# A change to a kernel

A Trainium2 kernel in Tile. Each change is traced through the code before it is run; then its result is given, and at the end why.

## The inputs

From the reference program:

~~~python
kernel_name = 'mk_gnn_preln_d1_gnn_r8_e49cb8'
_drawn_inputs = setup_inputs
def setup_inputs(seed: int=0):
    np.random.seed(seed)
    _w = jnp.asarray
    def _rec_inputs():
        import jax
        import jax.numpy as jnp
        _gk = jax.random.key(seed)
        x = -0.0003713 + 1 * jax.random.normal(jax.random.fold_in(_gk, 1), (6250, 256), jnp.float32)
        src = jax.random.randint(jax.random.fold_in(_gk, 2), (100000,), 0, 6250, jnp.int32)
        dst = jax.random.randint(jax.random.fold_in(_gk, 3), (100000,), 0, 6250, jnp.int32)
        _o = jnp.argsort(dst, stable=True)
        src = src[_o]
        dst = dst[_o]
        return (x, src, dst)
    x, src, dst = _rec_inputs()
    def _L0_gnn_setup():
        import jax, jax.numpy as jnp
        import numpy as np
        N = 6250
        E = 100000
        C = 256
        NOUT = 64
        NL = 4
        def _glorot(key, shape):
            fan_in, fan_out = (shape[-2], shape[-1])
            lim = np.sqrt(6.0 / (fan_in + fan_out)).astype(np.float32)
            return jax.random.uniform(key, shape, jnp.float32, -lim, lim)
        key = jax.random.key(seed)
        ks = jax.random.split(key, 16)
        inp = {'x': jax.random.normal(ks[0], (N, C), jnp.float32), 'src': jax.random.randint(ks[1], (E,), 0, N, jnp.int32), 'dst': jax.random.randint(ks[2], (E,), 0, N, jnp.int32), 'W1s': _glorot(ks[3], (NL - 1, C, C)), 'b1s': jax.random.normal(ks[4], (NL - 1, C), jnp.float32) * 0.01, 'W2s': _glorot(ks[5], (NL - 1, C, C)), 'b2s': jax.random.normal(ks[6], (NL - 1, C), jnp.float32) * 0.01, 'W3s': _glorot(ks[7], (NL - 1, C, C)), 'b3s': jax.random.normal(ks[8], (NL - 1, C), jnp.float32) * 0.01, 'cW1': _glorot(ks[9], (C, C)), 'cb1': jax.random.normal(ks[10], (C,), jnp.float32) * 0.01, 'cW2': _glorot(ks[11], (C, NOUT)), 'cb2': jax.random.normal(ks[12], (NOUT,), jnp.float32) * 0.01, 'cW3': _glorot(ks[13], (NOUT, C)), 'cb3': jax.random.normal(ks[14], (C,), jnp.float32) * 0.01}
        return inp
    _L0_gnn_all = _L0_gnn_setup()
    _L0_gnn_in = {k: v for k, v in _L0_gnn_all.items() if k in ('W1s', 'b1s', 'W2s', 'b2s', 'W3s', 'b3s', 'cW1', 'cb1', 'cW2', 'cb2', 'cW3', 'cb3')}
    del _L0_gnn_all
    return {'x': x, 'src': src, 'dst': dst, 'L0_gnn_W1s': _L0_gnn_in['W1s'], 'L0_gnn_b1s': _L0_gnn_in['b1s'], 'L0_gnn_W2s': _L0_gnn_in['W2s'], 'L0_gnn_b2s': _L0_gnn_in['b2s'], 'L0_gnn_W3s': _L0_gnn_in['W3s'], 'L0_gnn_b3s': _L0_gnn_in['b3s'], 'L0_gnn_cW1': _L0_gnn_in['cW1'], 'L0_gnn_cb1': _L0_gnn_in['cb1'], 'L0_gnn_cW2': _L0_gnn_in['cW2'], 'L0_gnn_cb2': _L0_gnn_in['cb2'], 'L0_gnn_cW3': _L0_gnn_in['cW3'], 'L0_gnn_cb3': _L0_gnn_in['cb3']}
def setup_inputs(seed=0):
    import zlib
    import numpy as np
    out = dict(_drawn_inputs(seed))
    spreads = {}
    factors = {'x': 36.531,
     'L0_gnn_b1s': 64.0,
     'L0_gnn_b2s': 39.015,
     'L0_gnn_b3s': 29.823,
     'L0_gnn_cb1': 200.0,
     'L0_gnn_cb2': 200.0,
     'L0_gnn_cb3': 200.0}
    for name, (base, spread) in spreads.items():
        noise = np.random.default_rng([zlib.crc32(name.encode()), seed]).standard_normal(out[name].shape)
        drawn = base * np.exp(spread * noise) if base else spread * noise
        out[name] = jnp.asarray(drawn.astype(out[name].dtype))
    for name, factor in factors.items():
        out[name] = (out[name] * factor).astype(out[name].dtype)
    return out
~~~

## The kernel

This version passes the check below. Parts that the changes do not touch are left out, as marked.

~~~python
from contextlib import ExitStack
import concourse.bass as bass
import concourse.tile as tile
from concourse import mybir
from concourse.masks import make_identity
from concourse._compat import with_exitstack
F32 = mybir.dt.float32
I32 = mybir.dt.int32
U8 = mybir.dt.uint8
F32R = mybir.dt.float32r
BF16 = mybir.dt.bfloat16
AF = mybir.ActivationFunctionType
OP = mybir.AluOpType
PSUM = bass.MemoryType.PSUM
DRAM = bass.MemoryType.DRAM
P = 128
# ... lines 17 to 36 left out
):
    nc = tc.nc
    N, C = x.shape
    (E,) = src.shape
    NLAYER = W1s.shape[0]
    NOUT = cW2.shape[1]
    EPS = 1e-5
    KC = C // P
# ... lines 45 to 51 left out
    AHEAD = 8
    GN = 4
    groups = [(t, min(GN, NT - t)) for t in range(0, NT, GN)]
    const = ctx.enter_context(tc.tile_pool(name="const", bufs=1))
    dram = ctx.enter_context(tc.tile_pool(name="dram", bufs=1, space=DRAM))
# ... lines 57 to 69 left out
    slots = dram.tile([P * NSLOT, 1], I32, name="slots")
    tables = [dram.tile([N + 1, C], F32, name=f"table{l}") for l in range(NLAYER + 1)]
    for tb in tables:
        nc.scalar.dma_start(out=tb[N:N + 1, :], in_=zrow)
    def rows_io(ap, t0, n, sb, load):
        whole = n if t0 + n < NT or LAST == P else n - 1
        if whole:
            d = ap[t0 * P:(t0 + whole) * P, :].rearrange("(t p) c -> p t c", p=P)
            s = sb[:, :whole, :]
            nc.sync.dma_start(out=s if load else d, in_=d if load else s)
        if whole < n:
            d = ap[(t0 + whole) * P:N, :]
            s = sb[:LAST, whole, :]
            nc.sync.dma_start(out=s if load else d, in_=d if load else s)
    def load_x(pool, t0, n):
        xt = pool.tile([P, GN, C], F32, name="xt", bufs=3)
# ... lines 86 to 90 left out
    def norm_relu(pool):
        for t0, n in groups:
            xt = load_x(pool, t0, n)
# ... lines 94 to 107 left out
    with tc.tile_pool(name="prep", bufs=1) as prep, tc.tile_pool(
        name="norm", bufs=2
    ) as norm, tc.tile_pool(
        name="prep_ps", bufs=2, space=PSUM
    ) as pps, tc.tile_pool(name="prep_ps1", bufs=1, space=PSUM) as pps1:
# ... lines 113 to 146 left out
        before = prep.tile([P, P], F32, name="before")
        nc.vector.tensor_scalar(before, before_i, 0.0, None, op0=OP.is_gt)
# ... lines 149 to 161 left out
        tiles = prep.tile([P, NB], F32, name="tiles")
# ... lines 163 to 169 left out
        nc.tensor.matmul(prior, before, cnt, start=True, stop=True)
# ... lines 171 to 184 left out
        for s in range(0, NSLOT, 512):
            w = min(512, NSLOT - s)
            row = pps1.tile([1, 512], F32, name="row")
# ... lines 188 to 197 left out
        slot = prep.tile([P, EC], I32, name="slot")
# ... lines 199 to 201 left out
        nc.vector.tensor_scalar(slot, slot, 7, None, op0=OP.arith_shift_right)
        addr = prep.tile([P, EC], I32, name="addr")
        nc.vector.scalar_tensor_tensor(addr, lane, float(NSLOT), slot, op0=OP.mult, op1=OP.add)
        scatters = []
        for c in range(EC):
            st = nc.gpsimd.indirect_dma_start(
                out=slots[:, :],
                out_offset=bass.IndirectOffsetOnAxis(ap=addr[:, c:c + 1], axis=0),
# ... lines 210 to 216 left out
        held = prep.tile([P, NSLOT], I32, name="held")
# ... lines 218 to 224 left out
        nc.vector.tensor_scalar(idx, held, 7, None, op0=OP.arith_shift_right)
# ... lines 226 to 228 left out
    wpool = ctx.enter_context(tc.tile_pool(name="weights", bufs=1))
# ... lines 230 to 247 left out
    for l in range(NLAYER):
        layers.append((
# ... lines 250 to 253 left out
    cw3 = wpool.tile([NOUT, C], F32, name="cw3")
    nc.scalar.dma_start(out=cw3, in_=cW3)
    head = (load_w("cw1", cW1), load_b("cb1", cb1), load_w("cw2", cW2), load_b("cb2", cb2),
            cw3, load_bcast("cb3", cb3))
    work = ctx.enter_context(tc.tile_pool(name="work", bufs=2))
    gath = ctx.enter_context(tc.tile_pool(name="gath", bufs=24))
    hots = ctx.enter_context(tc.tile_pool(name="hots", bufs=AHEAD + 4))
    ps_e = ctx.enter_context(tc.tile_pool(name="ps_e", bufs=3, space=PSUM))
    ps_m = ctx.enter_context(tc.tile_pool(name="ps_m", bufs=5, space=PSUM))
    def aggregate(table):
        rows, hot, at = {}, {}, {}
        def ready(j):
            rows[j] = gath.tile([P, C], F32, name="rows")
            nc.gpsimd.indirect_dma_start(
                out=rows[j], out_offset=None, in_=table[:, :],
                in_offset=bass.IndirectOffsetOnAxis(ap=idx[:, j:j + 1], axis=0),
            )
            hot[j] = hots.tile([P, P], F32, name="hot")
            nc.vector.tensor_scalar(hot[j], iota_lo, lo[:, j:j + 1], None, op0=OP.is_equal)
        with tc.manual_schedule(engines={mybir.EngineType.DVE}):
            for j in range(AHEAD):
                ready(j)
            for j in range(NTILE):
# ... lines 277 to 281 left out
                if j + AHEAD < NTILE:
                    ready(j + AHEAD)
                sums = ps_e.tile([P, C], F32, name="sums")
                nc.tensor.matmul(sums, hot.pop(j), rows.pop(j), start=True, stop=True)
                dest = acc[:, bass.ds(at[j % GR], C)]
                nc.vector.tensor_tensor(dest, dest, sums, OP.add)
    def dense(hin, k, w, b, m, width, name):
        mc = -(-m // P)
        mp = min(m, P)
        ht = work.tile([P, KC, GN * P], F32, name=name)
# ... lines 292 to 298 left out
    def mlp(weights, mid, table):
        w1, b1, w2, b2, w3, b3 = weights
        for t0, n in groups:
            width = n * P
            ht = work.tile([P, KC, GN * P], F32, name="ht")
# ... lines 304 to 311 left out
            if table is None:
                xt = load_x(work, t0, n)
                nc.gpsimd.tensor_tensor(xt[:, :n, :], xt[:, :n, :],
                                        b3[:, None, :].to_broadcast([P, n, C]), OP.add)
                o = work.tile([P, GN, C], F32, name="o")
            for i in range(0, n, 2):
                m = min(2, n - i)
                ps = ps_m.tile([P, 2, C], F32, name="ps")
                for q in range(m):
                    cols = slice((i + q) * P, (i + q + 1) * P)
                    if table is None:
                        nc.tensor.matmul(ps[:, q, :], h2[:mid, 0, cols], w3, start=True, stop=True)
                    else:
                        for c in range(KC):
                            nc.tensor.matmul(ps[:, q, :], h2[:, c, cols], w3[:, c, :],
                                             start=(c == 0), stop=(c == KC - 1))
                if table is None:
                    nc.vector.tensor_tensor(o[:, i:i + m, :], ps[:, :m, :], xt[:, i:i + m, :], OP.add)
                else:
                    nc.vector.tensor_tensor(acc3[:, t0 + i:t0 + i + m, :], ps[:, :m, :],
                                            b3[:, None, :].to_broadcast([P, m, C]), OP.add)
            if table is None:
                rows_io(out, t0, n, o, False)
            else:
                rows_io(table, t0, n, acc3[:, t0:t0 + n, :], False)
    for l in range(NLAYER):
        aggregate(tables[l])
        mlp(layers[l], C, tables[l + 1])
    aggregate(tables[NLAYER])
    mlp(head, NOUT, None)
@with_exitstack
def sorted_edges(
    ctx: ExitStack,
# ... lines 345 to 359 left out
    cW3: bass.AP,
    cb3: bass.AP,
    out: bass.AP,
):
    nc = tc.nc
    N, C = x.shape
    (E,) = src.shape
    NLAYER = W1s.shape[0]
    NOUT = cW2.shape[1]
    EPS = 1e-5
    KC = C // P
    NT = -(-N // P)
    LAST = N - (NT - 1) * P
# ... lines 373 to 376 left out
    W = 512
    AHEAD = 3
    BATCH = 4
    Q = P // 4
    TS = 9
    T = 2 * TS
    CUT = (3, 5)
    ROUNDS = [(3, 3), (4, 4), (0, 5), (1, 6), (2, 7), (None, 8)]
# ... lines 385 to 392 left out
    assert gone[-2] == panels[-1] and sorted(
        b + i for b, n in gone[:-2] + gone[-1:] + panels for i in range(n)) == list(range(NT))
    NQ = len(gone)
    PW = 4 * T
    left = [T * sum(n for _, n in gone[:q]) for q in range(NQ + 1)]
    const = ctx.enter_context(tc.tile_pool(name="const", bufs=1))
    dram = ctx.enter_context(tc.tile_pool(name="dram", bufs=1, space=DRAM))
    ps_g = ctx.enter_context(tc.tile_pool(name="ps_g", bufs=1, space=PSUM))
    ps_m = ctx.enter_context(tc.tile_pool(name="ps_m", bufs=2, space=PSUM))
    XY = const.tile([P, NT, 2 * C], F32R, name="XY")
    ident = const.tile([P, P], F32, name="ident")
    clT = const.tile([P, 2, GSUB, NSUB - S0], BF16, name="clT")
    cT, loT = clT[:, 0], clT[:, 1]
    idx = const.tile([P, left[NQ]], I32, name="idx")
    rel = const.tile([P, left[NQ]], F32, name="rel")
    colf = const.tile([P, P], F32, name="colf")
    cols = const.tile([P, HW], BF16, name="cols")
# ... lines 410 to 415 stand in the diff
        whole = n if t0 + n < NT or LAST == P else n - 1
        if whole:
            d = ap[t0 * P:(t0 + whole) * P, :].rearrange("(t p) c -> p t c", p=P)
            s = sb[:, :whole, :]
            nc.sync.dma_start(out=s if load else d, in_=d if load else s)
        if whole < n:
            for r0, r1 in ((0, LAST // 16 * 16), (LAST // 16 * 16, LAST)):
                d = ap[(t0 + whole) * P + r0:(t0 + whole) * P + r1, :]
                s = sb[r0:r1, whole, :]
                nc.sync.dma_start(out=s if load else d, in_=d if load else s)
# ... lines 426 to 430 left out
    def load_biases(pool):
        R = 3 * NLAYER + 2
        rows = pool.tile([R, C], F32, name="brows", bufs=1)
        nc.gpsimd.memset(rows, 0.0)
        r = 0
        for ap in (b1s, cb1, b2s, b3s, cb2):
            n, c = ap.shape if len(ap.shape) == 2 else (1, ap.shape[0])
            nc.scalar.dma_start(out=rows[r:r + n, :c], in_=ap if len(ap.shape) == 2
# ... lines 439 to 441 left out
        def turn():
            ps = ps_m.tile([P, W], F32, name="ps")
            for k in range(KC):
                nc.tensor.transpose(ps[:, k * R:(k + 1) * R], rows[:, k * P:(k + 1) * P],
                                    ident[:R, :R])
            nc.scalar.copy(bias, ps[:, :KC * R].rearrange("p (k r) -> p k r", k=KC))
        n = NLAYER + 1
        return turn, ([bias[:, :, l] for l in range(n)],
                      [bias[:, :, n + l] for l in range(NLAYER)] + [bias[:, :, R - 1]],
                      [bias[:, :, n + NLAYER + l] for l in range(NLAYER)])
    def fused(pool, w3_aps, w1_aps):
        loaded = []
        def load(l):
            if l < NLAYER:
                loaded.append((load_w("w3", w3_aps[l], pool, nc.scalar, bufs=2),
# ... lines 457 to 459 left out
        yield
        for l in range(NLAYER):
            w3, w1 = loaded[l]
            w3t = pool.tile([P, KC, C], F32, name="w3t", bufs=1)
            for k in range(KC):
                ps = ps_m.tile([P, W], F32, name="ps")
                for i in range(KC):
                    nc.tensor.transpose(ps[:, i * P:(i + 1) * P], w3[:, i, k * P:(k + 1) * P],
                                        ident)
                nc.scalar.copy(w3t[:, k, :], ps[:, :C])
            b3b = pool.tile([P, KC, P], F32, name="b3b", bufs=1)
            nc.gpsimd.tensor_copy(b3b, b3[l][:, :, None].to_broadcast([P, KC, P]))
            yield
            w = pool.tile([P, KC + 1, C], F32, name="w31", bufs=1)
            for i in range(KC + 1):
                ps = ps_m.tile([P, W], F32, name="ps")
                for k in range(KC):
                    left = w3t[:, k, i * P:(i + 1) * P] if i < KC else b3b[:, k, :]
                    nc.tensor.matmul(ps[:, :C], left, w1[:, k, :], start=(k == 0),
                                     stop=(k == KC - 1))
                nc.scalar.copy(w[:, i, :], ps[:, :C])
            nc.sync.dma_start(out=w31d[l], in_=w.rearrange("p k c -> p (k c)"))
            load(l + 2)
            yield
    split_e = dram.tile([E + P, 2], F32, name="split_e")
    def look(pool):
# ... lines 486 to 502 left out
        yield
# ... lines 504 to 511 left out
        nc.gpsimd.tensor_scalar(edge, edge, 0.5, None, op0=OP.add)
# ... lines 513 to 516 left out
        for h in range(2):
# ... lines 518 to 521 left out
            nc.vector.tensor_scalar(junk[:NSUB, e0:e1], ps[:NSUB, :e1 - e0], low[:NSUB, 0:1], None,
                                    op0=OP.is_lt, op1=OP.add, accum_out=half[:NSUB, h:h + 1])
        at = pool.tile([P, 1], F32, name="at_f", bufs=1)
        nc.vector.tensor_tensor(at[:NSUB], half[:NSUB, 0:1], half[:NSUB, 1:2], OP.add)
        nc.vector.tensor_scalar(at[:NSUB], at[:NSUB], -1.0, float(P), op0=OP.add, op1=OP.mult)
# ... lines 527 to 537 left out
        nc.vector.scalar_tensor_tensor(two[:U, :, 0], low4[:U], 1.0, hi4[:U],
                                       op0=OP.add, op1=OP.add)
        nc.scalar.copy(two[:U, :, 1], lane[:U])
# ... lines 541 to 546 left out
        nc.gpsimd.indirect_dma_start(
            out=near_i[:NSUB, :], out_offset=None, in_=dst.rearrange("(o e) -> o e", o=1),
# ... lines 549 to 554 left out
        yield
        place_i = pool.tile([P, NQ, PW], I32, name="hi", bufs=1)
        for q, (b, _) in enumerate(gone):
# ... lines 558 to 561 left out
        yield
        near = pool.tile([P, NEAR], F32, name="near", bufs=1)
        nc.vector.tensor_scalar(near[:NSUB], near_i[:NSUB], low[:NSUB, 0:1], None, op0=OP.subtract)
# ... lines 565 to 569 left out
        def windows(q0, q1):
            nc.vector.tensor_scalar(starts[:, q0:q1], less[:NSUB, q0:q1], at[:NSUB, 0:1], 2.0,
                                    op0=OP.add, op1=OP.mult)
            for q in range(q0, q1):
                nc.gpsimd.indirect_dma_start(
                    out=wds[:NSUB, q, :, :].rearrange("p e t -> p (e t)"), out_offset=None,
# ... lines 576 to 579 left out
        for q0, q1, a0, a1 in ((0, 4, 11, 13), (4, 8, 13, 15), (8, 11, 15, 17)):
# ... lines 581 to 583 left out
            for q in range(q0, q1):
                nc.vector.tensor_scalar(junk[:NSUB], near[:NSUB], float(GD * q), None,
                                        op0=OP.is_lt, op1=OP.add, accum_out=less[:NSUB, q:q + 1])
# ... lines 587 to 599 left out
        some = pool.tile([P, NQ, PW], F32, name="rel", bufs=1)
# ... lines 601 to 626 left out
        for q, (_, n) in enumerate(gone):
            for w, e in ((gd, dst), (gs, src)):
                nc.gpsimd.indirect_dma_start(
                    out=w[:n * T, q, :], out_offset=None, in_=e.rearrange("(o e) -> o e", o=1),
                    in_offset=bass.IndirectOffsetOnAxis(ap=from_i[:n * T, q:q + 1], axis=1),
                )
        yield
        H = GSUB // 4
        for q0 in range(0, GSUB, H):
# ... lines 636 to 640 left out
            for t, o in ((r, cT), (wds[:, q0:q0 + H, :, 1], loT)):
# ... lines 642 to 645 left out
                nc.scalar.copy(o[:, q0:q0 + H, :],
                               ps[:, :H * NSUB].rearrange("p (q s) -> p q s", q=H)[:, :, S0:])
            yield
        fd = pool.tile([P, NQ, P], F32, name="wds", bufs=1)
        fs = pool.tile([P, NQ, P], F32, name="near", bufs=1)
        for q, (_, n) in enumerate(gone):
            nc.vector.tensor_scalar(fd[:n * T, q, :], gd[:n * T, q, :], base[:n * T, q:q + 1], None,
                                    op0=OP.subtract)
            nc.vector.scalar_tensor_tensor(fd[:n * T, q, :], colf[:n * T], skip[:n * T, q:q + 1],
                                           fd[:n * T, q, :], op0=OP.is_ge, op1=OP.mult)
            nc.scalar.copy(fs[:n * T, q, :], gs[:n * T, q, :])
        for t, o in ((fd, rel), (fs, idx)):
            ps = ps_m.tile([P, W], F32, name="ps")
            for q, (_, n) in enumerate(gone):
                nc.tensor.transpose(ps[:, left[q]:left[q + 1]], t[:n * T, q, :],
                                    ident[:n * T, :n * T])
            if o is rel:
                nc.vector.tensor_scalar(o, ps[:, :left[NQ]], -1.0, None, op0=OP.add)
            else:
                nc.vector.tensor_copy(o, ps[:, :left[NQ]])
        yield
# ... lines 667 to 673 left out
        nc.vector.tensor_scalar(size[:NSUB, 0:1], less[:NSUB, GSUB:], less[:NSUB, 0:1],
                                float(TS * P), op0=OP.subtract, op1=OP.is_gt)
        nc.vector.tensor_scalar(size[:NSUB, 1:2], less[:NSUB, Q // GD:Q // GD + 1],
                                less[:NSUB, 0:1], float(CUT[1] * P), op0=OP.subtract, op1=OP.is_gt)
        nc.vector.tensor_scalar(size[:NSUB, 2:3], less[:NSUB, Q // GD:Q // GD + 1],
                                less[:NSUB, 0:1], float(CUT[0] * P), op0=OP.subtract, op1=OP.is_lt)
# ... lines 680 to 684 left out
        nc.vector.tensor_reduce(total, bad[:1, :4], axis=mybir.AxisListType.X, op=OP.add)
        nc.vector.tensor_scalar(good, total, 0.0, None, op0=OP.is_equal)
        yield
    def normed(pool, ps_t, ps_z):
# ... lines 689 to 695 left out
        def load(t0):
# ... lines 697 to 700 left out
            rows_io(x, t0, n, xs[t0], True)
# ... lines 702 to 721 left out
        def turn(s):
            n = pairs[s][1]
            hs = h.pop(s)
# ... lines 725 to 730 left out
            nc.scalar.copy(ht[s][:, :, :n * P],
                           pt.rearrange("p (c n) -> p c n", c=KC)[:, :, :n * P])
        def times(s):
            n = pairs[s][1]
            t = ht.pop(s)
# ... lines 736 to 740 left out
        def high(s):
            i0, n = pairs[s]
            v = zp[s][:, :n * C].rearrange("p (i c) -> p i c", c=C)
            nc.scalar.copy(XY[:, i0:i0 + n, :C], v)
            zs[s] = pool.tile([P, 2, C], F32, name="zs", bufs=3)
            nc.scalar.copy(zs[s][:, :n, :], v)
        def low(s):
            i0, n = pairs[s]
            nc.vector.tensor_tensor(XY[:, i0:i0 + n, C:],
                                    zp.pop(s)[:, :n * C].rearrange("p (i c) -> p i c", c=C),
                                    XY[:, i0:i0 + n, :C].bitcast(F32), OP.subtract)
        def keep(s):
            i0, n = pairs[s]
            rows_io(tables[0], i0, n, zs.pop(s), False)
        for t0 in range(0, 4 * G, G):
            load(t0)
        yield
        for s in range(G):
            moments(s)
        yield
        for s in range(len(pairs) + 5):
            for lag, f in ((3, high), (0, scale), (1, turn), (2, times), (-G, moments), (3, low),
                           (5, keep)):
                if 0 <= s - lag < len(pairs) and (f is not moments or s - lag >= G):
                    f(s - lag)
            if s % (G // 2) == G // 2 - 1 and (s + 1) * 2 + 3 * G < NT:
                load((s + 1) * 2 + 3 * G)
            yield
    with tc.manual_schedule():
        with tc.tile_pool(name="prep", bufs=2) as prep, tc.tile_pool(
            name="ps_t", bufs=2, space=PSUM
        ) as ps_t, tc.tile_pool(name="ps_z", bufs=2, space=PSUM) as ps_z:
            looked = look(prep)
            next(looked)
            rows = normed(prep, ps_t, ps_z)
            next(rows)
# ... lines 777 to 779 left out
            ahead_w = fused(prep, [W3s[l] for l in range(NLAYER)],
                            [W1s[l + 1] for l in range(NLAYER - 1)] + [cW1])
            next(ahead_w)
            next(looked)
# ... lines 784 to 786 left out
            next(looked)
            next(rows)
# ... lines 789 to 791 left out
            for i, _ in enumerate(rows):
                if i < 3 or i % 2 == 0:
                    next(looked, None)
            for _ in looked:
                pass
        work = ctx.enter_context(tc.tile_pool(name="work", bufs=1))
        mat = {}
        weights = {}
        def load_weights(l):
            w2 = load_w("w2", W2s[l] if l < NLAYER else cW2, work, nc.sync)
            if l < NLAYER:
# ... lines 803 to 811 stand in the diff
            weights[l] = w2, w3
        batches = [(p, s, q0) for p, (b0, n) in enumerate(panels)
                   for s in range(2 * b0, 2 * (b0 + n)) for q0 in range(0, GSUB, BATCH)]
        hot = {}
        pairs = {}
        def pair(hots, k):
            if k < len(batches):
                s = batches[k][1]
                pairs[s] = hots.tile([P, 2, GSUB, 2], BF16, name="pairs", bufs=3)
                nc.scalar.copy(pairs[s], clT[:, :, :, s - S0, None].to_broadcast([P, 2, GSUB, 2]))
# ... lines 822 to 827 left out
        def low_hot(hots, k):
            if k < len(batches):
                p, s, q0 = batches[k]
                lo = hots.tile([P, BATCH, P], BF16, name="lo", bufs=2)
                one_hot(lo, lanes, pairs[s][:, 1, q0:q0 + BATCH, :], P)
                hot[k] = [lo]
        def high_hot(hots, k):
            if k < len(batches):
                p, s, q0 = batches[k]
                hi = hots.tile([P, BATCH, HW], BF16, name="hi", bufs=2)
                one_hot(hi, cols, pairs[s][:, 0, q0:q0 + BATCH, :], HW)
                hot[k].append(hi)
        def build(hots, ats, ps_b):
            each = GSUB // BATCH
            pair(hots, 0)
            low_hot(hots, 0)
            high_hot(hots, 0)
            step = 0
            for k, (p, s, q0) in enumerate(batches):
                i, half = divmod(s - 2 * panels[p][0], 2)
                if half == 0 and q0 == 0:
                    at = ats.tile([P, NT, P], U8, name="at", bufs=2)
                lo, hi = hot.pop(k)
                if q0 == 0:
                    pair(hots, k + each)
                for q in range(0, BATCH, 2):
                    if q == 0:
                        low_hot(hots, k + 1)
                    elif q == 2:
                        high_hot(hots, k + 1)
# ... lines 858 to 864 left out
                    step += 1
                    if step % 4:
                        nc.scalar.copy(o, v)
                    else:
                        nc.vector.tensor_copy(o, v)
                    if half and q0 + q + 2 == GSUB:
                        own = at[:, panels[p][0] + i, :]
                        nc.vector.tensor_tensor(own, own, ident, OP.add)
                        nc.sync.dma_start(out=mats[p][:, i, :], in_=at.rearrange("p h d -> p (h d)"))
                    yield
        CH = 7
        def fetch(l, p):
            n = panels[p][1]
            c = len(mat.setdefault((l, p), [])) * P
            at = chunks.tile([P, 4, CH * P], U8, name="at", bufs=4)
            nc.sync.dma_start(out=at[:, :n, :], in_=mats[p][:, :, c:c + CH * P])
            mat[l, p].extend(at[:, :n, j * P:(j + 1) * P] for j in range(CH))
        due, now, free = [], [0], [0]
        def later(n, fn):
            due.append((now[0] + n, fn))
        def tick():
            now[0] += 1
            run = [f for t, f in due if t <= now[0]]
            due[:] = [(t, f) for t, f in due if t > now[0]]
            for f in run:
                f()
        used, kept, wanted, lent = set(), set(), [], [0]
        BACK = 3
        def split(j, m, z):
# ... lines 894 to 899 stand in the diff
                bring()
        def bring():
            while wanted and lent[0] < BACK:
                l, j = wanted.pop(0)
                lent[0] += 1
                z = work.tile([P, 1, C], F32, name="back", bufs=BACK)
                if j == NT - 1 and LAST < P:
                    nc.vector.memset(z, 0.0)
                rows_io(tables[l + 1], j, 1, z, True)
                def back(j=j, z=z):
                    split(j, 1, z)
                    later(1, given)
                later(5, back)
# ... lines 913 to 915 left out
        def mlp(l, b0, n, h1, hurry):
            w = n * P
            end = l == NLAYER
            mid = NOUT if end else C
            mp = min(mid, P)
            start = max(now[0] + 2 - hurry, free[0])
            free[0] = start + (5 + (n + 1) // 2 if hurry else 8)
            h2 = []
            def second(i):
                if i == 0:
                    h2.append(work.tile([P, KC, W], F32, name="h2"))
                ps = ps_m.tile([P, W], F32, name="ps")
                for c in range(KC):
                    nc.tensor.matmul(ps[:mp, :w], weights[l][0][:, c, i * P:i * P + mp],
                                     h1[:, c, :w], start=(c == 0), stop=(c == KC - 1))
                later(2, lambda: nc.scalar.activation(h2[0][:mp, i, :w], ps[:mp, :w], AF.Relu,
                                                      bias=b2[l][:mp, i:i + 1]))
            def third(i):
# ... lines 934 to 940 stand in the diff
                    nc.vector.tensor_tensor(xt[:, :m, :], xt[:, :m, :],
                                            w3[1][:, None, :].to_broadcast([P, m, C]), OP.add)
                ps = ps_m.tile([P, W], F32, name="ps")
                for q in range(m):
                    nodes = slice((i + q) * P, (i + q + 1) * P)
                    o = ps[:, q * C:(q + 1) * C]
                    if end:
                        nc.tensor.matmul(o, h2[0][:mp, 0, nodes], w3[0], start=True, stop=True)
                    else:
                        for c in range(KC):
                            nc.tensor.matmul(o, h2[0][:, c, nodes], w3[:, c, :],
# ... lines 952 to 958 stand in the diff
                z = work.tile([P, 2, C], F32, name="zz", bufs=3)
# ... lines 960 to 967 stand in the diff
                    else:
                        for j in blocks:
                            reload(l, j)
                    if sum(1 for k, _ in kept if k == l) == NT:
                        layers[l + 1].begin(now[0])
                        later(1, lambda: load_weights(l + 1))
                later(3 - hurry, store)
            def at(t, fn):
                due.append((t, fn))
            for i in range(-(-mid // P)):
                at(start + i, lambda i=i: second(i))
            for i in range(0, n, 2):
                at(start + 5 - hurry + i // 2, lambda i=i: third(i))
        class Gathered:
            def __init__(self, l):
# ... lines 983 to 985 left out
                self.blocks = [(b, n, i, left[q] + i * T)
                               for q, (b, n) in enumerate(gone) for i in range(n)
                               if l == 0 or (b, n) != panels[-1]]
                self.own = {}
                self.visits = [(g, rounds) for g in range(len(self.blocks)) for rounds in VISITS[l > 0]]
                self.n = len(self.visits)
                self.rows = {}
                self.upto = [0]
                for _, rounds in self.visits:
                    self.upto.append(self.upto[-1] + 2 * len(self.tiles(rounds)))
            @staticmethod
            def tiles(rounds):
                return sorted({k for r in rounds for k in ROUNDS[r] if k is not None})
            def begin(self, t):
                self.first = when[t] + LEAD
                self.pace = (when[self.end] - self.first) / (self.upto[-1] - self.upto[1])
            def send(self, upto):
                while self.sent < min(upto, self.n):
                    g, rounds = self.visits[self.sent]
                    if rounds[0] == 0:
                        b, _, i, _ = self.blocks[g]
                        z = work.tile([P, 1, C], F32, name="own", bufs=3)
                        if b + i == NT - 1 and LAST < P:
                            nc.vector.memset(z, 0.0)
                        rows_io(tables[self.l], b + i, 1, z, True)
# ... lines 1011 to 1021 stand in the diff
            def advance(self):
                if self.first is None:
                    return
                self.send(self.done + ahead[self.l > 0])
                while self.done < self.n and when[min(now[0], len(units))] >= self.first + (
                        self.upto[self.done + 1] - self.upto[1]) * self.pace:
                    self.add()
                    self.send(self.done + ahead[self.l > 0])
            def one_hots(self, v):
                g, rounds = self.visits[v]
# ... lines 1032 to 1038 stand in the diff
                            nc.vector.tensor_tensor(
                                hot[:, i, :, :],
                                colf[:, None, i * Q:(i + 1) * Q].to_broadcast([P, 2, Q]),
                                rel[:, o + k:o + k + TS + 1:TS, None].to_broadcast([P, 2, Q]),
                                OP.is_equal)
            def add(self):
                v = self.done
                g, rounds = self.visits[v]
                b, n, i, _ = self.blocks[g]
                if rounds[0] == 0:
                    self.sums = ps_g.tile([P, W], F32, name="sums")
                if v == 0:
                    self.one_hots(0)
                end = rounds[-1] == len(ROUNDS) - 1
# ... lines 1053 to 1063 stand in the diff
                if end:
# ... lines 1065 to 1071 stand in the diff
                def turn():
                    if g % 2 == 0:
                        self.pt = ps_g.tile([P, KC, 2 * P], F32, name="pt")
                    i = g % 2
                    for c in range(KC):
                        nc.tensor.transpose(self.pt[:, c, i * P:(i + 1) * P],
# ... lines 1078 to 1085 left out
                later(2 if b == gone[-1][0] else 3, turn)
        EARLY = 8
        PRE = (GSUB * panels[0][1] + EARLY) // 2
        last = [len(panels) - 1 - (l == 0) for l in range(NLAYER + 1)]
        units = [(0, -1, j) for j in range(PRE)] + [
            (l, p, j) for l in range(NLAYER + 1) for p in range(last[l] + 1) for j in range(NT)]
        ahead = [2, 3]
        LEAD, TAIL = 75, 8
        ends = [PRE + NT * sum(k + 1 for k in last[:l + 1]) for l in range(NLAYER + 1)]
        when = [0.0]
        for l, p, _ in units:
            beside = panels[p + 1][1] / 3 if l == 0 and p >= 0 else 0
            when.append(when[-1] + (panels[p][1] + 2 + beside if p >= 0 else 7))
        VISITS = [[[0, 1, 2], [3, 4, 5]], [[0, 1, 2], [3, 4, 5]]]
        layers = [Gathered(l) for l in range(NLAYER + 1)]
        ready, ring = [PRE], {}
        def prepare(u):
            while ready[0] < min(u, len(units)):
                l, p, j = units[ready[0]]
                if l and late is None:
                    return
                if j % CH == 0:
                    while len(mat.get((l, p), ())) < min(NT, j + 3 * CH):
# ... lines 1109 to 1112 left out
                a = rings.tile([P, W], F32R, name="a")
                o = a[:, :n * P].rearrange("p (i d) -> p i d", i=n)
                if l == 0 or j % 2 == 0:
                    nc.scalar.copy(o, mat[l, p][j])
# ... lines 1117 to 1120 left out
        def product(l, p, ps_a, beside):
            b0, n = panels[p]
            w = n * P
            agg = [ps_a.tile([P, W], F32, name="agg") for _ in range(KC)]
            for j in range(NT):
# ... lines 1126 to 1128 left out
                prepare(u + 1 + AHEAD)
                if beside is not None:
                    goal = goals[u - PRE]
                    while built[0] < goal:
                        next(beside)
                        built[0] += 1
                a = ring.pop(u)
# ... lines 1136 to 1141 left out
                if p == last[l]:
                    used.add((l, j))
                    reload(l, j)
            h1 = work.tile([P, KC, W], F32, name="h1", bufs=2)
            hurry = p == last[l]
            for c in range(KC):
                if hurry and c:
                    nc.vector.tensor_scalar(h1[:, c, :w], agg[c][:, :w], b1[l][:, c:c + 1], 0.0,
                                            op0=OP.add, op1=OP.max)
# ... lines 1151 to 1153 left out
            mlp(l, b0, n, h1, hurry)
# ... lines 1155 to 1157 left out
        for l, p, j in units[PRE:PRE + NT * (last[0] + 1)]:
            need = GSUB * sum(n for _, n in panels[:p + 1])
            front = (GSUB * panels[p + 1][1]) * min(j + 1, NT - 2 * CH - 3) // (NT - 2 * CH - 3)
            even = GSUB * panels[0][1] + EARLY + (
                total - GSUB * panels[0][1] - EARLY) * (p * NT + j + 1) // ((last[0] + 1) * NT - 2)
            goals.append(min(total, max(need + front, even)))
        late = None
        chunks = ctx.enter_context(tc.tile_pool(name="chunks", bufs=1))
# ... lines 1166 to 1172 stand in the diff
            layers[0].begin(0)
            layers[0].send(ahead[0])
            beside = build(hots, ats, ps_b)
            while now[0] < PRE:
                for _ in range(2):
                    next(beside)
                    built[0] += 1
                tick()
                layers[0].advance()
                if built[0] == GSUB * panels[0][1]:
                    for _ in range(3):
                        fetch(0, 0)
            for p in range(last[0] + 1):
# ... lines 1186 to 1193 stand in the diff
                product(l, p, ps_a, None)
        while due:
            tick()
            layers[NLAYER].advance()
@with_exitstack
def kernel_body(
    ctx: ExitStack,
# ... lines 1201 to 1214 left out
    cW3: bass.AP,
    cb3: bass.AP,
    out: bass.AP,
):
    nc = tc.nc
    keep = ctx.enter_context(tc.tile_pool(name="keep", bufs=1))
    good = keep.tile([1, 1], I32, name="good")
    rest = (x, src, dst, W1s, b1s, W2s, b2s, W3s, b3s, cW1, cb1, cW2, cb2, cW3, cb3, out)
# ... lines 1223 to 1230 left out
def kernel(**inputs):
# ... lines 1232 to 1236 left out
    for name in _INS:
        a = _np.ascontiguousarray(inputs[name])
        arrays[f"in_{name}_dram"] = a
        args.append(nc.dram_tensor(f"in_{name}_dram", a.shape, mybir.dt.from_np(a.dtype), kind="ExternalInput").ap())
    shape, dtype = _OUT
    args.append(nc.dram_tensor("out_0_dram", shape, mybir.dt.from_np(_np.dtype(dtype)), kind="ExternalOutput").ap())
# ... lines 1243 to 1246 left out
~~~

## The check

Each version is built for the chip and then run in the instruction-level simulator with its race detector on. The run must end, and the outputs must be finite and agree with the reference within bounds. A version can fail by a data race, a semaphore race, a deadlock, NaN or inf, wrong values, a read of memory that it has not written, or a refusal by the build. The simulator fills memory that was never written with NaN and refuses most reads of bytes that still belong to an earlier tile. Tile gives a tile its slot at its first write; tiles of one tag take their slots in the order in which the code first writes them, while other ready work may be reordered; a deadlock over slots is found when the kernel is built.

## Change 1, to the kernel above

~~~diff
--- before.py
+++ after.py
@@ -410,6 +410,7 @@
     lanes = const.tile([P, P], BF16, name="lanes")
     eps = const.tile([P, 1], F32, name="eps")
     tables = [dram.tile([N, C], F32, name=f"table{l}") for l in range(NLAYER + 1)]
+    thirds = [dram.tile([N, 3 * C], BF16, name=f"thirds{l}") for l in range(1, NLAYER + 1)]
     w31d = [dram.tile([P, (KC + 1) * C], F32, name=f"w31_{l}") for l in range(NLAYER)]
     mats = [dram.tile([P, n, NT * P], U8, name=f"mat{p}") for p, (_, n) in enumerate(panels)]
     def rows_io(ap, t0, n, sb, load):
@@ -803,9 +804,9 @@
                 w3 = work.tile([P, KC + 1, C], F32, name="w3")
                 nc.sync.dma_start(out=w3.rearrange("p k c -> p (k c)"), in_=w31d[l])
             else:
-                w3 = late.tile([NOUT, C], F32, name="cw3", bufs=1)
-                nc.sync.dma_start(out=w3, in_=cW3)
-                row = late.tile([P, C], F32, name="cb3r", bufs=1)
+                w3 = work.tile([P, KC + 1, C], F32, name="w3")
+                nc.sync.dma_start(out=w3[:NOUT, 0, :], in_=cW3)
+                w3, row = w3[:NOUT, 0, :], w3[:, 1, :]
                 nc.sync.dma_start(out=row, in_=bass.AP(tensor=cb3.tensor, offset=cb3.offset,
                                                        ap=[[0, P], [1, C]]))
                 w3 = (w3, row)
@@ -894,6 +895,22 @@
             nc.scalar.copy(XY[:, j:j + m, :C], z[:, :m, :])
             later(1, lambda: nc.vector.tensor_tensor(XY[:, j:j + m, C:], z[:, :m, :],
                                                      XY[:, j:j + m, :C].bitcast(F32), OP.subtract))
+        def in_thirds(l, j, z, lag):
+            tri = work.tile([P, 1, 3 * C], BF16, name="tri", bufs=2)
+            left = work.tile([P, C], F32, name="left", bufs=1)
+            t = [tri[:, 0, i * C:(i + 1) * C] for i in range(3)]
+            steps = [
+                lambda: nc.scalar.copy(t[0], z),
+                lambda: nc.vector.tensor_tensor(left, z, t[0], OP.subtract),
+                lambda: nc.scalar.copy(t[1], left),
+                lambda: (nc.vector.tensor_tensor(t[2], left, t[1], OP.subtract),
+                         rows_io(thirds[l - 1], j, 1, tri, False)),
+            ]
+            for i, step in enumerate(steps):
+                if lag is None:
+                    step()
+                else:
+                    later(lag + i, step)
         def reload(l, j):
             if (l, j) in used and (l, j) in kept and l < NLAYER:
                 wanted.append((l, j))
@@ -934,7 +951,7 @@
                 m = min(2, n - i)
                 w3 = weights[l][1]
                 if end:
-                    xt = late.tile([P, 2, C], F32, name="xt", bufs=3)
+                    xt = late.tile([P, 2, C], F32, name="xt", bufs=2)
                     if b0 + i + m == NT and LAST < P:
                         nc.vector.memset(xt[:, m - 1, :], 0.0)
                     rows_io(x, b0 + i, m, xt, True)
@@ -952,7 +969,7 @@
                                              start=(c == 0), stop=(c == KC - 1))
                 v = ps[:, :m * C].rearrange("p (q c) -> p q c", c=C)
                 if end:
-                    z = late.tile([P, 2, C], F32, name="z", bufs=2)
+                    z = work.tile([P, 2, C], F32, name="zz", bufs=3)
                     later(2, lambda: nc.vector.tensor_tensor(z[:, :m, :], v, xt[:, :m, :], OP.add))
                     later(4, lambda: rows_io(out, b0 + i, m, z, False))
                     return
@@ -960,8 +977,11 @@
                 later(2, lambda: nc.vector.tensor_tensor(
                     z[:, :m, :], v, w3[:, KC:, :].to_broadcast([P, m, C]), OP.add))
                 def store():
+                    blocks = range(b0 + i, b0 + i + m)
+                    for j in blocks:
+                        in_thirds(l + 1, j, z[:, j - b0 - i, :],
+                                  None if hurry else 2 * (j - b0 - i) + 1)
                     rows_io(tables[l + 1], b0 + i, m, z, False)
-                    blocks = range(b0 + i, b0 + i + m)
                     kept.update((l, j) for j in blocks)
                     if all((l, j) in used for j in blocks):
                         split(b0 + i, m, z)
@@ -1011,11 +1031,15 @@
                         self.own[g] = z
                     for k in self.tiles(rounds):
                         for h in range(2):
-                            t = gath.tile([P, C], F32, name="rows")
+                            if self.l:
+                                t = gath.tile([P, 3 * C], BF16, name="rows")
+                            else:
+                                t = gath.tile([P, C], F32, name="rows")
                             self.rows[g, h, k] = t
                             o = self.blocks[g][3] + h * TS + k
                             nc.gpsimd.indirect_dma_start(
-                                out=t, out_offset=None, in_=tables[self.l][:, :],
+                                out=t, out_offset=None,
+                                in_=thirds[self.l - 1][:, :] if self.l else tables[0][:, :],
                                 in_offset=bass.IndirectOffsetOnAxis(ap=idx[:, o:o + 1], axis=0),
                             )
                     self.sent += 1
@@ -1032,7 +1056,7 @@
                 o = self.blocks[g][3]
                 self.hots = {}
                 for r in rounds:
-                    hot = work.tile([P, 2, 2, Q], F32, name="hot", bufs=6)
+                    hot = gath.tile([P, 2, 2, Q], BF16 if self.l else F32, name="hot", bufs=6)
                     for i, k in enumerate(ROUNDS[r]):
                         if k is not None:
                             self.hots[r, i] = hot[:, i, :, :]
@@ -1053,11 +1077,19 @@
                 for r in rounds:
                     for h in range(2):
                         for m, k in enumerate(ROUNDS[r]):
-                            if k is not None:
-                                nc.tensor.matmul(
-                                    self.sums[(2 * h + m) * Q:(2 * h + m + 1) * Q, :C],
-                                    self.hots[r, m][:, h, :], self.rows[g, h, k], start=(r == 0),
-                                    stop=(r == (len(ROUNDS) - 2 if m == 0 else len(ROUNDS) - 1)))
+                            if k is None:
+                                continue
+                            o = self.sums[(2 * h + m) * Q:(2 * h + m + 1) * Q, :]
+                            t = self.rows[g, h, k]
+                            stop = r == (len(ROUNDS) - 2 if m == 0 else len(ROUNDS) - 1)
+                            if self.l:
+                                nc.tensor.matmul(o, self.hots[r, m][:, h, :], t[:, :2 * C],
+                                                 start=(r == 0), stop=False)
+                                nc.tensor.matmul(o[:, :C], self.hots[r, m][:, h, :], t[:, 2 * C:],
+                                                 start=False, stop=stop)
+                            else:
+                                nc.tensor.matmul(o[:, :C], self.hots[r, m][:, h, :], t,
+                                                 start=(r == 0), stop=stop)
                 self.done += 1
                 if self.done < self.n:
                     self.one_hots(self.done)
@@ -1065,7 +1097,11 @@
                     self.finish(b, n, i, self.sums, self.own.pop(g))
             def finish(self, b, n, g, sums, own):
                 u = work.tile([P, C], F32, name="u", bufs=1)
-                later(1, lambda: nc.vector.tensor_tensor(u, sums[:, :C], own[:, 0, :], OP.add))
+                def gather_up():
+                    nc.vector.tensor_tensor(u, sums[:, :C], own[:, 0, :], OP.add)
+                    if self.l:
+                        nc.vector.tensor_tensor(u, sums[:, C:], u, OP.add)
+                later(1, gather_up)
                 if g == 0:
                     self.h1 = work.tile([P, KC, W], F32, name="h1", bufs=2)
                 h1 = self.h1
@@ -1166,7 +1202,7 @@
         with tc.tile_pool(name="hots", bufs=1) as hots, tc.tile_pool(
             name="ats", bufs=1
         ) as ats, tc.tile_pool(name="rings", bufs=AHEAD + 2) as rings, tc.tile_pool(
-            name="gath", bufs=24
+            name="gath", bufs=21
         ) as gath, tc.tile_pool(
             name="ps_a", bufs=2, space=PSUM
         ) as ps_a, tc.tile_pool(name="ps_b", bufs=2, space=PSUM) as ps_b:
@@ -1186,8 +1222,8 @@
                 product(0, p, ps_a, beside)
             assert next(beside, None) is None and built[0] == total
         late = ctx.enter_context(tc.tile_pool(name="late", bufs=1))
-        rings = ctx.enter_context(tc.tile_pool(name="rings2", bufs=AHEAD + 4))
-        gath = ctx.enter_context(tc.tile_pool(name="gath2", bufs=26))
+        rings = ctx.enter_context(tc.tile_pool(name="rings2", bufs=AHEAD + 3))
+        gath = ctx.enter_context(tc.tile_pool(name="gath2", bufs=22))
         ps_a = ctx.enter_context(tc.tile_pool(name="ps_a2", bufs=4, space=PSUM))
         for l in range(1, NLAYER + 1):
             for p in range(last[l] + 1):
~~~

### Trace

1. Hunks in order.
- a. New DRAM tiles `thirds`, three of `[N, 3*C]` BF16, 1536 bytes a row.
- b. Head weights move from `late` to work tag `w3`, `[P, 3, C]` F32: `cW3` into `[:64, 0, :]`, `cb3` broadcast into `[:, 1, :]`.
- c. New `in_thirds`: work tags `tri` (bufs 2) and `left` (bufs 1), four steps, a store to `thirds[l-1]`.
- d. `xt` bufs 3 to 2.
- e. The head's `z` moves to work tag `zz` (bufs 3).
- f. `store` calls `in_thirds(l+1, ...)` per block with lag `None` or `2*(j-b0-i)+1`.
- g. Gathers for `self.l > 0` read `thirds[self.l-1]` into BF16 `rows`.
- h. `hot` moves to `gath`, BF16 for l > 0.
- i. Matmuls in `add`: 512 columns then 256 columns into `sums`.
- j. `gather_up` adds `sums[:, C:]`.
- k. `gath` 24 to 21, `rings2` 7 to 6, `gath2` 26 to 22.

2. Hunk b. The name `w3` is already a work tag with one slot, so the head's tile is written after layer 2's readers release it, as earlier layers do. The tuple on the right of `w3, row = ...` is evaluated on the whole tile. `third` reads `w3[0]` (64 partitions, 256 columns) and `w3[1]` (128 partitions); both are written by the two DMAs. Plane 2 and `[64:, 0, :]` are unwritten and unread.

3. Hunk c, values. t0 = bf16(z); left = z - t0; t1 = bf16(left); t2 = bf16(left - t1). The sum carries about 24 bits. All operands are SBUF and start at partition 0. For j = 48, `rows_io` stores `LAST` = 6250 - 48·128 = 106 rows, as 0:96 and 96:106, so every row below N gets written once all 49 blocks are stored.

4. Hunk f, does `left` with one slot survive two blocks? Take a non-hurry `store` with m = 2 at tick T. Both `in_thirds` calls run at T and allocate tri A, left A, tri B, left B. Block A has lag 1: t0A at T+1, left A written at T+2, read at T+3, last read at T+4. Block B has lag 2·1+1 = 3: t0B at T+3, left B written at T+4, read at T+5 and T+6. At tick T+4 two entries are due. `due` keeps append order and `run` preserves it. A's four steps were appended before B's, so A step 3 (`t[2] = left - t[1]`, DVE) is emitted before B step 1 (write of left B, DVE). The release of left A precedes the first write of left B, and this pair closes.

5. Two stores of one `mlp`. With n up to 4, `for i in range(0, n, 2)` gives `third(0)` at start+5 and `third(2)` at start+6, from `at(start + 5 - hurry + i // 2, ...)`. With hurry false, `later(3 - hurry, store)` puts the stores at T = start+8 and T+1. A panel width of 4 is indicated by `chunks.tile([P, 4, CH * P])`, `W = 512` and `PW = 4 * T`; the lines defining `panels` are left out. For any n ≥ 3, block C of the second store has lag 1 from T+1: t0C at T+2, left C written at T+3, read at T+4, last read at T+5.

6. Emission by tick.
- T+1: ACT t0A (tri A takes slot 0).
- T+2: DVE writes left A; ACT t0C (tri C takes slot 1).
- T+3: ACT t1A reads left A; ACT t0B (tri B, third live `tri`, needs tri A released); DVE writes left C.
- T+4: DVE `t[2]` of A reads left A, then the store of tri A; DVE writes left B; ACT t1C.
At T+3 the write of left C needs the only `left` slot. Left A is released only after its read at T+4, a DVE instruction emitted later.

7. Can reordering rescue it? All of this sits inside `with tc.manual_schedule():`, and the code paces its emission with `later` and `tick` for that reason. The Trainium skill, page "PSUM — Partial Sum Buffer", states that the ScalarE and VectorE queues are strict FIFO. With emission order kept on DVE, the write of left C waits for the release of left A, which waits for A step 3 behind it on the same queue: a cycle. Suppose instead A step 3 could be pulled ahead. Tiles of one tag are still first written in code order: `left` A, C, B, D and `tri` A, C, B, D. Then A completes, C completes, B and D follow, with no cycle. The cycle therefore rests on the manual schedule holding program order per engine, which its name and the kernel's tick structure indicate.

8. A second cycle candidate on `tri`. t0B at T+3 on ACT waits for tri A's release, which needs DVE step 3 of A and its DMA. That needs t1A, emitted before t0B on ACT, so this alone would resolve. For m = 2 in the second store, t0D at T+4 waits for tri C, whose t1C comes earlier in that tick's order. `tri` alone closes; `left` does not.

9. Is a non-hurry `mlp` with n ≥ 3 and `end` false reached? `hurry = p == last[l]`, so panels before the last of layer 0 are non-hurry. `Gathered.finish` also leads to `mlp` on lines left out. 49 blocks are split into groups with tiles sized for 4, so such a call occurs in layer 0.

10. Hurry case. With lag `None` the four steps run inline per block, and `left` is released before the next write. A lagged block from an earlier `mlp` may still be open; `free[0]` spaces starts by 8 ticks, so this is secondary.

11. Hunk g, ordering. `layers[l+1].begin` is called in the `store` that completes `kept`. If that store is non-hurry, its `thirds` writes come up to 6 ticks later, while `send` could emit gathers at the next `advance`. That would be a read of unwritten rows. It depends on which store comes last, probably the hurried last panel, and it would be met only after the build.

12. Hunk i, PSUM bits. Each (h, m) owns quadrant 2h+m of the `sums` bank. `ROUNDS[0] = (3, 3)` gives both m a `start` at r = 0, covering all 512 columns; that is one bank. The next matmul adds t2 into `[:C]` where the bits are set. Columns `C:` hold the t1 sums, and `gather_up` adds them with one PSUM input per instruction. BF16 one-hots are exact, and `is_equal` computes from F32 inputs. This part is correct.

13. Hunk k, slots. Tiles per visit: rounds 0 to 2 use {0, 3, 4, 5}, 8 tiles; rounds 3 to 5 use {1, 2, 6, 7, 8}, 10 tiles. Layer 0 with `ahead` 2 holds 18, within 21. For l > 0, `ahead` is 3, so `send(done + 3)` keeps three visits: 8+10+8 = 26 or 10+8+10 = 28. The passing code had 26, under 28, so a gather on the GpSimd queue already waits for PE to release rows; that wait resolves because `add` of the oldest visit does not depend on later gathers. With 22 the two oldest visits (18) still fit. The space total cannot be formed from the printed lines.

14. Weighing. The one-slot `left` is wanted by block C at T+3 while block A's last read is emitted at T+4 on the same in-order engine under the manual schedule. This occurs on every non-hurry panel of three or more blocks and would be found at build. An SBUF overflow is possible but not established; the early `thirds` gather ranks after both. The forecast is a deadlock over slots.

Verdict before the run: it deadlocks (chance of passing: 10 in 100).

### Result

The version deadlocked.

~~~text
DeadlockException: Deadlock detected!
Tile left_3054 (needed by I-3166, InstTensorTensor from kernel.py::904) is waiting for a slot of tag 'left' (without tag= or offset=, a tile's tag is its name) of pool 'work' (bufs=1); all of that tag's slots are held by left_3029.
Tile tri_3030 (needed by I-3164, InstTensorCopy from kernel.py::903) is waiting for a slot of tag 'tri' (without tag= or offset=, a tile's tag is its name) of pool 'work' (bufs=2); all of that tag's slots are held by tri_3028, tri_3053.
Tile rows_3332 (needed by I-3335, InstDMACopy from kernel.py::1040) is waiting for a slot of tag 'rows' (without tag= or offset=, a tile's tag is its name) of pool 'gath' (bufs=21); all of that tag's slots are held by rows_2906, rows_2910, rows_2914, rows_2918, rows_2922, rows_2926, rows_2930, rows_2934, rows_3101, rows_3105, rows_3109, rows_3113, rows_3117, rows_3121, rows_3125, rows_3129, rows_3133, rows_3137, rows_3320, rows_3324, rows_3328.
If the tiles on a line above must be live at the same time, raise bufs= for their tag or give some of them another tag.
  line 1279, in kernel: with tile.TileContext(nc) as tc:
~~~

## Trying a fix

Step 6 found this fault: left_3054 is block C's, left_3029 block A's, and tri_3030 block B's behind tri_3028 and tri_3053. The rows line is consequential. The lag in `store` needs removing; that also closes step 11's late writes, whereas a second `left` slot would not.

~~~diff
--- before.py
+++ after.py
@@ -981,5 +981,5 @@
                     for j in blocks:
                         in_thirds(l + 1, j, z[:, j - b0 - i, :],
-                                  None if hurry else 2 * (j - b0 - i) + 1)
+                                  None)
                     rows_io(tables[l + 1], b0 + i, m, z, False)
                     kept.update((l, j) for j in blocks)
~~~

Each block now emits its four steps and its store before the next block writes `left` or `tri`, so every release comes earlier in program order. No memory is added, and `begin` follows the emission of all writes to `thirds`. The remaining risks are the change's own space total and `gath2`, where 22 slots face up to 28 rows; the old 26 was already below 28 and passed. A pass is more likely than not. Chance of passing: 77 in 100.

The patched version passed the check.

The pass confirms that in-place steps end the slot deadlock and that the pools fit. It does not test step 11's hazard alone, and the patched version was not run on a chip. The patch cures the fault but gives up all deferral of the four steps beside other work, more than the `left` slot alone required. The `lag` parameter's `later` branch is now dead code and can be removed.

## Why change 1 failed

The deciding rule is that under `tc.manual_schedule()` a tile's first write must not be emitted ahead of the instruction that releases its slot when both stand on one engine's queue. It is inferred from the slots that the message names, from the manual schedule holding the emission order, and from the Trainium skill, page "PSUM — Partial Sum Buffer", by which VectorE's queue is strict FIFO. Before the change, `store` used no one-slot scratch tile: `split` took its residue from the three-slot `zz` tile.

On a chip. The build stops while the instructions are being ordered, so no program exists and nothing reaches a chip.

The trace in hindsight. The forecast was right. Steps 5 and 6 decided it. Step 14 overstates in saying "every non-hurry panel of three or more blocks": in the head (`end` true) `third` returns before `store`, so `in_thirds` is not called there. Step 9 rested on the left-out `panels` lines, and step 7 on the name `manual_schedule`; the deadlock on `left` bears both out. Step 8's `tri` wait does appear in the message, likely downstream of `left`. Step 10's reason is unsound: the spacing is `5 + (n + 1) // 2` after a hurried `mlp`, and the 8 ticks after a non-hurried one do not close the case. With two blocks in its second store, that `mlp` last reads `left` at start + 15, while a hurried `mlp` begun 8 ticks later would write `left` at start + 14. The printed lines do not show whether two such calls ever stand that close. Step 14's space doubt is settled by the pass, since the patched version keeps the change's pool sizes. Step 11's early gather of `thirds` was not run alone; in the patched version each block's store to `thirds` is emitted before `kept` is updated and `begin` is called.

To carry over. When a change adds a one-slot scratch tile whose steps are deferred by tick offsets under a manual schedule, lay out the ticks across neighbouring calls as well as within one call. Where a slot's last read and its next first write stand on one engine, check that the read is emitted first. Where they stand on different engines, check that nothing the read waits for is queued behind the waiting write or behind work that waits for it.
